# A change to a kernel

A Trainium2 kernel in Tile for eight cores. Each change is traced through the code before it is run; then its result is given, and at the end why.

## The inputs

From the reference program:

~~~python
kernel_name = 'mk_flamingo_gated_d1_seqx_r8_b5b1f0'
~~~

The reference program's inputs, by name, type and shape, before any split over the cores:

~~~text
x: bfloat16 [16, 128, 128]
ctx_1024: bfloat16 [16, 128, 128]
g_xattn: bfloat16 [1]
g_ffn: bfloat16 [1]
L0_xattn_Wq: bfloat16 [128, 128]
L0_xattn_bq: bfloat16 [128]
L0_xattn_qk_b: bfloat16 [128]
L0_xattn_Wv: bfloat16 [128, 128]
L0_xattn_bv: bfloat16 [128]
L0_ffn_Wqkv: bfloat16 [6, 128, 3072]
L0_ffn_q_scale: bfloat16 [6, 64]
L0_ffn_k_scale: bfloat16 [6, 64]
L0_ffn_Wo: bfloat16 [6, 1024, 128]
L0_ffn_ln_g: bfloat16 [6, 128]
L0_ffn_ln_b: bfloat16 [6, 128]
L0_ffn_W1: bfloat16 [6, 128, 682]
L0_ffn_b1: bfloat16 [6, 682]
L0_ffn_W2: bfloat16 [6, 341, 128]
L0_ffn_b2: bfloat16 [6, 128]
~~~

## The kernel

This version passes the check below.

~~~python
import numpy as np
import ml_dtypes
import concourse.bass as bass
from concourse import mybir
F = mybir.dt.float32
B = mybir.dt.bfloat16
AF = mybir.ActivationFunctionType
OP = mybir.AluOpType
AX = mybir.AxisListType
NL, H, T, C = 6, 16, 128, 128
INNER, DI = 1024, 341
LN2 = 0.6931471805599453
ISC = float(1.0 / np.sqrt(128 / 16))
def input_shard_spec():
    ax = ("core_a", "core_b", "hbm")
    return {"x": (ax, None, None), "ctx_1024": (ax, None, None)}
def _tables():
    f = np.arange(32, dtype=np.float64)
    inv_freq = 1.0 / 10000.0 ** (2 * f / 64)
    t = np.arange(T, dtype=np.float64)
    ang = inv_freq[:, None] * t[None, :]
    base = (2 * f + 0.4 * 64) / (1.4 * 64)
    sc = base[:, None] ** ((t[None, :] - 64) / 16.0)
    cos, sin = np.cos(ang), np.sin(ang)
    cq, sq, ck, sk = 8 * cos * sc, 8 * sin * sc, cos / sc, sin / sc
    tab = np.stack([cq, ck, sq, sk], 1)
    tab = np.tile(tab, (4, 1, 1)).astype(np.float32)
    i = np.arange(T)
    ok = (i[None, :] >= i[:, None]) & (i[None, :] <= i[:, None] + 32)
    mask = np.where(ok, 0.0, -1e30).astype(np.float32)
    ident = np.eye(128, dtype=np.float32)
    cent = (np.eye(128) - 1.0 / 128).astype(np.float32)
    ones = np.full((128, 128), 1.0 / 128, np.float32)
    sel = np.zeros((128, 4), np.float32)
    sel[np.arange(128), np.arange(128) // 32] = 1
    cb = np.concatenate([ident, cent, ones, sel, mask], 1).astype(ml_dtypes.bfloat16)
    return tab, cb, ident
HOP = {"pe": 0.20, "dve": 0.14, "act": 0.15, "pool": 0.14}
TBL = 1.28
def pe(cols, n=1):
    return cols / 2050.0 + 0.003 * n
def vps(n):
    return 0.065 + 0.00104 * n
def vbf(n):
    return 0.065 + 0.00052 * n
def ac(n):
    return 0.06 + 0.000833 * n
def po_(n):
    return 0.11 + 0.00208 * n
TB = {"LDG": -0.66, "R": 0.5, "S": -1.3, "T": -0.3, "X": -1.36, "XA": -1.1, "XF": -3.22, "av": 1.97, "ex": -0.86, "exF": 4.55, "exa": -1.63, "exb": -3.37, "fin": -0.14, "fl": 0.7, "ge": -1.24, "h": 2.14, "hb": -4.11, "hh": 4.97, "kr": -2.66, "ln": 3.87, "lnF": 2.72, "lna": -0.0, "lnb": -3.16, "lnc": 0.91, "ltab": 0.5, "mine": 6.0, "mk": 3.16, "mx": -3.46, "o": 3.57, "oT": -1.28, "pT": -5.4, "pc": 5.27, "pf": 5.84, "pln": 2.09, "pm": 5.22, "pn": -6.83, "pox": -1.05, "pqs": -4.42, "proj": -3.56, "pt": -1.85, "ptp": 2.13, "pv": -1.06, "pvF": 1.39, "qk": -3.39, "qks": -2.41, "qv": -3.8, "qvT": -0.92, "qvb": -0.02, "rc": 3.98, "sqF": -0.2, "ss": -1.45, "st": -0.25, "sx": 1.31, "tT": -2.41, "tg": 2.76, "tge": 0.62, "tr": 2.6, "v": -4.97, "va": -0.14, "wo": 2.53, "wqvT": -1.67, "wqvTc": 6.01, "x1T": -4.73, "x1b": 2.44, "xgF": 9.55, "xn": -3.05, "xnF": 5.28, "xsA": 2.04, "xsAb": -3.52, "xsAt": -2.1, "xsFb": 3.94, "xsFt": 2.22, "y": 0.03, "y2b": -3.55, "yx": -5.57}
PEN = {"XA.act": 0.71, "XA.dve": 0.98, "XF.act": 0.01, "XF.dve": 0.22, "kr.dve": 0.12, "kr.pool": -0.32, "mine.act": 0.77, "mine.dve": 0.29, "p.dve": -0.78, "p.pool": -0.46, "qk.act": -0.48, "qk.dve": -0.92, "qvT.act": -0.79, "qvT.dve": 0.44, "sq.act": 1.02, "sq.dve": 0.57, "sq.pool": 0.41, "va.act": -0.42, "va.dve": -0.21, "xgF.dve": 1.04, "xgF.pool": 0.91, "xsAb.act": -0.85, "xsAb.dve": -0.35, "xsAt.act": -0.83, "xsAt.dve": 0.92, "xsFb.act": -0.93, "xsFb.dve": 0.1, "xsFt.act": -0.71, "xsFt.dve": 0.34}
class Op:
    __slots__ = ("eng", "fn", "deps", "table", "alloc", "bias", "idx", "bl", "succ", "start", "end", "on", "uses", "name", "rel", "key", "pen")
class Sched:
    def __init__(self, banks=7):
        self.ops, self.lastw, self.readers = [], {}, {}
        self.banks = banks
        self.tiles = {}
        self.avail = {}
    def op(self, name, eng, reads, writes, fn, table=None, alloc=None, bias=0.0):
        o = Op()
        o.name, o.eng, o.fn, o.table, o.alloc, o.bias = name, eng, fn, table, alloc, bias
        o.deps, o.succ, o.idx = {}, [], len(self.ops)
        o.key = name.rstrip("0123456789")
        o.bias += TB.get(o.key, 0.0)
        o.pen = {e: PEN.get(o.key + "." + e, 0.0) for e in eng}
        o.rel = max([self.avail.get(r, 0.0) for r in reads], default=0.0)
        for r in reads:
            if r in self.lastw:
                o.deps[self.lastw[r].idx] = 1
            self.readers.setdefault(r, []).append(o)
        for w in writes:
            for q in self.readers.get(w, []):
                if q is not o:
                    o.deps[q.idx] = 1
            if w in self.lastw:
                o.deps[self.lastw[w].idx] = 1
            self.lastw[w] = o
            self.readers[w] = []
        o.uses = [r for r in list(reads) + list(writes) if r in self.tiles or r == alloc]
        if alloc is not None:
            self.tiles[alloc] = [0, None]
            o.uses = list(dict.fromkeys(o.uses + [alloc]))
        o.uses = list(dict.fromkeys(o.uses))
        for t in o.uses:
            self.tiles[t][0] += 1
        o.deps = list(o.deps)
        self.ops.append(o)
        return o
    def run(self):
        ops = self.ops
        for o in ops:
            for d in o.deps:
                ops[d].succ.append(o)
        for o in reversed(ops):
            c = min(o.eng.values())
            o.bl = c + max([s.bl + 0.15 for s in o.succ], default=0.0)
        indeg = [len(o.deps) for o in ops]
        ready = [o for o in ops if not indeg[o.idx]]
        free = {"pe": 0.0, "dve": 0.0, "act": 0.0, "pool": 0.0}
        bank_free = {i: 0.0 for i in range(self.banks)}
        left = {t: v[0] for t, v in self.tiles.items()}
        where, lastuse, last = {}, {}, {}
        tstate, pending = "e", 0
        order = []
        n = len(ops)
        done = 0
        self.busy = {k: 0.0 for k in free}
        while done < n:
            best = None
            cand = []
            for o in ready:
                if o.alloc is not None and not bank_free:
                    continue
                for e, c in o.eng.items():
                    if e == "act":
                        if o.table == "e" and tstate == "g":
                            continue
                        if o.table == "g" and tstate != "g":
                            continue
                    est = max(free[e], o.rel)
                    for t in o.uses:
                        u = last.get(t)
                        if u is not None and u[1] != e and u[0] + HOP[u[1]] > est:
                            est = u[0] + HOP[u[1]]
                    for d in o.deps:
                        q = ops[d]
                        t = q.end + (0.0 if (q.on == e == "pe") else HOP[q.on])
                        if t > est:
                            est = t
                    if o.alloc is not None:
                        t = min(bank_free.values())
                        if t > est:
                            est = t
                    cand.append((est, e, c, o))
            if not cand:
                raise RuntimeError("schedule stuck")
            per = {}
            for x in cand:
                k = x[3].idx
                if k not in per or x[0] + x[2] + x[3].pen[x[1]] < per[k][0] + per[k][2] + x[3].pen[per[k][1]]:
                    per[k] = x
            tmin = min(x[0] for x in per.values())
            pick = max((x for x in per.values() if x[0] <= tmin + 0.02), key=lambda x: (x[3].bl + x[3].bias, -x[3].idx))
            est, e, c, o = pick
            if o.table == "LDG":
                pending += 1
                c = TBL if tstate != "g" else 0.0
                o.uses = o.uses
                o.name = "LDG" if c else "NOP"
                tstate = "g"
            o.start, o.end, o.on = est, est + c, e
            free[e] = o.end
            self.busy[e] += c
            if o.alloc is not None:
                b = min(bank_free, key=lambda i: bank_free[i])
                del bank_free[b]
                where[o.alloc] = b
                self.tiles[o.alloc][1] = b
                lastuse[o.alloc] = 0.0
            for t in o.uses:
                left[t] -= 1
                last[t] = (o.end, e)
                lastuse[t] = max(lastuse[t], o.end + HOP[e])
                if left[t] == 0:
                    bank_free[where[t]] = lastuse[t]
            order.append(o)
            if o.table == "g":
                pending -= 1
                if pending == 0:
                    order.append("LDE")
                    free["act"] += TBL
                    self.busy["act"] += TBL
                    tstate = "e"
            ready.remove(o)
            for s in o.succ:
                indeg[s.idx] -= 1
                if not indeg[s.idx]:
                    ready.append(s)
            done += 1
        self.order = order
        return max(o.end for o in ops)
GRP = 2
MKG = 2
BIAS1 = -9.28
AVAIL = {"x_tok": 2.7, "ctx": 3.0, "wqv": 3.3, "brow": 4.0, "gg": 5.0, "qsr": 7.0, "tab": 8.0, "wqkv0": 9.0, "maskt": 12, "lnr": 13, "b1r": 14, "w10": 15, "wo0": 13, "w20": 17}
for _l in range(1, NL):
    for _k, _n in enumerate(("wqkv", "wo", "w1", "w2")):
        AVAIL[f"{_n}{_l}"] = 17 + 7 * (_l - 1) + 3 + _k
def program(S, E):
    def x_attn(b):
        n = f"{b}"
        o = S.op
        o("st6" + n, {"dve": 0.27}, ["x_tok"], ["mv" + n], lambda e: E.bn(b))
        o("lna" + n, {"act": 0.19}, ["mv" + n], ["lta" + n], lambda e: E.ln_a(b), table="e")
        o("exa" + n, {"act": 0.10}, ["lta" + n], ["rs" + n], lambda e: E.ex_a(b), table="e")
        o("xn0" + n, {"dve": 0.22}, ["rs" + n, "mv" + n, "x_tok"], ["xn0" + n], lambda e: E.xn0(b))
        p = "p_t" + n
        o("tr" + n, {"pe": pe(384, 3)}, ["xn0" + n, "x_tok", "ctx"], [p], lambda e: E.tr0(b), alloc=p)
        o("tT" + n, {"dve": 0.27}, [p], ["tT" + n], lambda e: E.tT(b))
        p2 = "p_q" + n
        o("qvb" + n, {"pe": pe(512, 4)}, ["brow", "mv" + n], [p2], lambda e: E.qvb(b), alloc=p2)
        o("qv" + n, {"pe": pe(384, 3)}, ["tT" + n, "wqvT"], [p2], lambda e: E.qv(b))
        o("qvT" + n, {"dve": 0.47, "act": 0.4}, [p2], ["qvT" + n], lambda e: E.qvT(b, e))
        p3 = "p_s" + n
        o("sx" + n, {"pe": pe(128)}, ["qvT" + n], [p3], lambda e: E.sx(b), alloc=p3)
        o("mx" + n, {"dve": 0.40}, [p3], ["nms" + n], lambda e: E.mx(b))
        o("ex" + n, {"act": 0.34}, [p3, "nms" + n], ["pe" + n], lambda e: E.exx(b), table="e")
        o("pn" + n, {"dve": 0.35}, ["pe" + n], ["pn" + n], lambda e: E.pn(b))
        p4 = "p_p" + n
        o("ptp" + n, {"pe": pe(128)}, ["pn" + n], [p4], lambda e: E.ptp(b), alloc=p4)
        o("pT" + n, {"dve": 0.13}, [p4], ["pT" + n], lambda e: E.pT(b))
        p5 = "p_o" + n
        o("pox" + n, {"pe": pe(128)}, ["pT" + n, "qvT" + n], [p5], lambda e: E.pox(b), alloc=p5)
        o("x1b" + n, {"dve": 0.26}, [p5, "tg", "tT" + n], ["x1b" + n], lambda e: E.x1b(b))
        o("x1T" + n, {"dve": 0.26}, [p5, "tg", "tT" + n], ["x1T" + n], lambda e: E.x1T(b))
        p6 = "p_m" + n
        o("pm" + n, {"pe": pe(128)}, ["x1b" + n], [p6], lambda e: E.pm(b), alloc=p6)
        o("sq0" + n, {"act": 0.17}, [p6], ["sq0" + n], lambda e: E.sq0(b))
        o("pv0" + n, {"pe": pe(128)}, ["sq0" + n], [p6], lambda e: E.pv0(b))
        o("lnb" + n, {"act": 0.25}, [p6], ["ltb" + n], lambda e: E.ln_b(b), table="e")
        o("exb" + n, {"act": 0.20}, ["ltb" + n], ["rstd0" + n], lambda e: E.ex_b(b), table="e")
        o("xsA0" + n, {"dve": 0.40}, ["rstd0" + n, p6], ["xsAt" + n, "xsAb" + n], lambda e: E.xs0(b))
        o("X0" + n, {"dve": 0.20}, ["rstd0" + n, p6], ["X" + n], lambda e: E.X0(b))
    def front(b, l):
        n = f"{b}"
        o = S.op
        bi = BIAS1 if b else 0.0
        pu = f"_{l}_{n}"
        for g in range(4):
            G = f"{g}{n}"
            p = f"pqk{g}" + pu
            o("proj" + G, {"pe": pe(512, 16)}, ["xsAt" + n, "xsAb" + n, f"wqkv{l}"], [p], lambda e, g=g, p=p: E.proj(b, l, g, p), alloc=p, bias=bi)
            o("qk" + G, {"act": ac(512), "dve": vps(512)}, [p], ["qk" + G], lambda e, g=g, p=p: E.qk(b, g, p, e), bias=bi)
            o("sq" + G, {"dve": vbf(512), "pool": po_(512), "act": 0.53}, ["qk" + G], ["sq" + G], lambda e, g=g: E.sq(b, g, e), bias=bi)
        ng = E.grp
        for g0 in range(0, 4, ng):
            G = f"{g0}{n}"
            p2 = f"ss{g0}" + pu
            for g in range(g0, g0 + ng):
                o(f"ss{g}{n}", {"pe": pe(70)}, [f"sq{g}{n}"], [p2], lambda e, g=g, p=p2: E.ss(b, g, p), alloc=p2 if g == g0 else None, bias=bi)
            o("fl" + G, {"dve": 0.08}, [p2], ["fl" + G], lambda e, g=g0, p=p2: E.fl(b, g, p), bias=bi)
            o("ln" + G, {"act": 0.11}, ["fl" + G], ["lt" + G], lambda e, g=g0: E.ln_c(b, g), table="e", bias=bi)
            o("ex" + G, {"act": 0.20}, ["lt" + G], ["rr" + G], lambda e, g=g0: E.ex_c(b, g), table="e", bias=bi)
        for hf in range(2):
            p = f"pv{hf}" + pu
            o(f"v{hf}" + n, {"pe": pe(512)}, ["xsAt" + n, "xsAb" + n, f"wqkv{l}"], [p], lambda e, h=hf, p=p: E.vproj(b, l, h, p), alloc=p, bias=bi)
            o(f"va{hf}" + n, {"act": ac(512), "dve": vps(512)}, [p], [f"va{l % 2}{hf}" + n], lambda e, h=hf, p=p: E.va(b, l, h, p, e), bias=bi)
        for g in range(4):
            G = f"{g}{n}"
            p = f"R{g}" + pu
            o("R" + G, {"pe": pe(256, 8)}, [f"rr{g - g % E.grp}{n}"], [p], lambda e, g=g, p=p: E.R(b, g, p), alloc=p, bias=bi)
            o("t0" + G, {"dve": vbf(512)}, [p, "qk" + G], [f"t0{G}"], lambda e, g=g, p=p: E.t0(b, g, p), bias=bi)
            for k in range(2):
                o(f"p12{k}" + G, {"dve": vbf(512), "pool": po_(512)}, [f"t0{G}", f"ltab{l}"], [f"p12{k}" + G], lambda e, g=g, k=k: E.p12(b, l, g, k, e), bias=bi)
            for s in range(2):
                o(f"kr{s}" + G, {"pool": po_(128), "dve": 0.2}, ["p121" + G], [f"kr{s}" + G], lambda e, g=g, s=s: E.kr(b, g, s, e), bias=bi)
    def back(b, l):
        n = f"{b}"
        o = S.op
        bi = BIAS1 if b else 0.0
        pu = f"_{l}_{n}"
        for r in range(4):
            p = f"st{r}" + pu
            o(f"mk{r}" + n, {"pe": pe(512)}, [f"t0{MKG}{n}", "maskt"], [p], lambda e, r=r, p=p: E.mask(p), alloc=p, bias=bi)
        sts = [f"st{r}" + pu for r in range(4)]
        for g in range(4):
            o(f"S{g}" + n, {"pe": pe(512, 16)}, [f"{t}{g}{n}" for t in ("p120", "kr0", "kr1")], sts, lambda e, g=g: E.scores(b, g, sts), bias=bi)
        for r in range(4):
            G = f"{r}{n}"
            p = f"st{r}" + pu
            o("pt" + G, {"act": ac(512)}, [p], ["pt" + G], lambda e, r=r, p=p: E.expo(b, r, p), table="e", bias=bi)
            p2 = f"po{r}" + pu
            o("av" + G, {"pe": pe(260, 4)}, ["pt" + G, f"va{l % 2}{r // 2}{n}"], [p2], lambda e, r=r, p=p2: E.av(b, l, r, p), alloc=p2, bias=bi)
            o("rc" + G, {"dve": 0.09}, [p2], ["rc" + G], lambda e, r=r, p=p2: E.rc(b, l, r, p), bias=bi)
            o("o" + G, {"dve": vps(256)}, [p2, "rc" + G], ["o" + G], lambda e, r=r, p=p2: E.o(b, l, r, p), bias=bi)
            p3 = f"pot{r}" + pu
            o("T" + G, {"pe": pe(256, 2)}, ["o" + G], [p3], lambda e, r=r, p=p3: E.trans(b, r, p), alloc=p3, bias=bi)
            o("oT" + G, {"dve": 0.20, "act": ac(256)}, [p3], ["oT" + G], lambda e, r=r, p=p3: E.oT(b, r, p, e), bias=bi)
        py = "py" + pu
        o("yx" + n, {"pe": pe(512)}, ["oT0" + n, "X" + n], [py], lambda e: E.yx(b, py), alloc=py, bias=bi)
        for r in range(4):
            o(f"wo{r}" + n, {"pe": pe(256, 2)}, [f"oT{r}" + n, f"wo{l}"], [py], lambda e, r=r: E.wo(b, l, r, py), bias=bi)
        cp = {"act": 0.17, "dve": 0.2}
        o("xsFt" + n, cp, [py], ["xsFt" + n], lambda e: E.xst(b, py, 0, e), bias=bi)
        o("xsFb" + n, cp, [py], ["xsFb" + n], lambda e: E.xsb(b, py, 0, e), bias=bi)
        o("XF" + n, cp, [py], ["X" + n], lambda e: E.xres(b, py, e), bias=bi - 3)
        pc = "pc" + pu
        o("pc" + n, {"pe": pe(128)}, ["xsFt" + n, "xsFb" + n], [pc], lambda e: E.pc(b, pc), alloc=pc, bias=bi)
        o("sqF" + n, {"act": 0.16}, [pc], ["sqF" + n], lambda e: E.sqF(b, pc), bias=bi)
        o("pvF" + n, {"pe": pe(128)}, ["sqF" + n], [pc], lambda e: E.pvF(b, pc), bias=bi)
        o("lnF" + n, {"act": 0.25}, [pc], ["ltF" + n], lambda e: E.lnF(b, pc), table="e", bias=bi)
        o("exF" + n, {"act": 0.20}, ["ltF" + n], ["rsF" + n], lambda e: E.exF(b), table="e", bias=bi)
        o("LDG", {"act": TBL}, ["rsF" + n], ["gtab" + n], None, table="LDG", bias=bi)
        o("xnF" + n, {"dve": 0.20}, [pc, "rsF" + n], ["xn2" + n], lambda e: E.xnF(b, pc), bias=bi)
        o("xgF" + n, {"dve": 0.10, "pool": 0.25}, ["xn2" + n, "lnconst"], ["xnF" + n], lambda e: E.xgF(b, l, e), bias=bi)
        ph = [f"ph{k}" + pu for k in range(2)]
        for k in (1, 0):
            o(f"hb{k}" + n, {"pe": pe(384, 3)}, ["b1r", "xsFt" + n], [ph[k]], lambda e, k=k: E.hbias(l, k, ph[k]), alloc=ph[k], bias=bi)
            o(f"h{k}" + n, {"pe": pe(384, 3)}, ["xnF" + n, f"w1{l}"], [ph[k]], lambda e, k=k: E.h(b, l, k, ph[k]), bias=bi)
        o("ge" + n, {"act": 0.37}, [ph[1], "gtab" + n], ["ge" + n], lambda e: E.ge(b, ph[1]), table="g", bias=bi + 5)
        o("hh" + n, {"dve": 0.47}, [ph[0], "ge" + n], ["hh" + n], lambda e: E.hh(b, ph[0]), bias=bi)
        p2 = "py2" + pu
        o("y2b" + n, {"pe": pe(640)}, ["xnF" + n, "X" + n, "lnconst"], [p2], lambda e: E.y2b(b, l, p2), alloc=p2, bias=bi)
        o("y2" + n, {"pe": pe(384, 3)}, ["hh" + n, f"w2{l}"], [p2], lambda e: E.y2(b, l, p2), bias=bi)
        if l < NL - 1:
            o("xsAt" + n, cp, [p2], ["xsAt" + n], lambda e: E.xst(b, p2, 1, e), bias=bi)
            o("xsAb" + n, cp, [p2], ["xsAb" + n], lambda e: E.xsb(b, p2, 1, e), bias=bi)
            o("XA" + n, cp, [p2], ["X" + n], lambda e: E.xres(b, p2, e), bias=bi - 3)
        else:
            o("fin" + n, {"dve": 0.27}, [p2, "x1T" + n, "tg"], ["fin" + n], lambda e: E.fin(b, p2))
    def final(b):
        n = f"{b}"
        p = "pf" + n
        S.op("pf" + n, {"pe": pe(512)}, ["fin" + n], [p], lambda e: E.pf(b, p), alloc=p)
        S.op("mine" + n, {"act": 0.2, "dve": 0.2}, [p], ["mine" + n], lambda e: E.mine(b, p, e))
    o = S.op
    S.avail.update(AVAIL)
    o("wqvT", {"pe": pe(256, 2)}, ["wqv"], ["p_w"], lambda e: E.pw(), alloc="p_w")
    o("wqvTc", {"dve": 0.2}, ["p_w"], ["wqvT"], lambda e: E.wqvTc())
    o("tge", {"act": 0.1}, ["gg"], ["tge"], lambda e: E.tge(), table="e")
    o("tg", {"dve": 0.4}, ["tge"], ["tg"], lambda e: E.tg())
    o("pqs", {"pe": pe(64)}, ["qsr"], ["p_qs"], lambda e: E.pqs(), alloc="p_qs")
    o("qks", {"dve": 0.1}, ["p_qs"], ["qks"], lambda e: E.qks())
    o("pln", {"pe": pe(64)}, ["lnr"], ["p_ln"], lambda e: E.pln(), alloc="p_ln")
    o("lnc", {"dve": 0.17}, ["p_ln"], ["lnconst"], lambda e: E.lnc())
    x_attn(0)
    x_attn(1)
    for l in range(NL):
        for k in range(4):
            o(f"ltab{l}", {"pool": 0.57}, ["qks", "tab"], [f"ltab{l}"] if k == 3 else [f"ltab{l}{k}"], lambda e, l=l, k=k: E.ltab(l, k))
            S.lastw[f"ltab{l}"] = S.ops[-1]
    for l in range(NL):
        for b in range(2):
            front(b, l)
        for b in range(2):
            back(b, l)
    for b in range(2):
        final(b)
def kernel(tc, ins, outs):
    nc = tc.nc
    out = outs[0]
    tab_np, cb_np, id_np = _tables()
    tab_d = nc.inline_tensor(tab_np.reshape(128, 512), name="ropetab")
    cb_d = nc.inline_tensor(cb_np, name="constb")
    idf_d = nc.inline_tensor(id_np, name="identf")
    from contextlib import ExitStack
    es = ExitStack()
    with es:
        P = es.enter_context(tc.sbuf_pool(name="pers", bufs=1))
        PS = es.enter_context(tc.psum_pool(name="ps", bufs=1))
        dma = nc.sync.dma_start
        x_tok = P.tile([128, 2, 128], B, name="x_tok")
        ctx_tok = P.tile([128, 2, 128], B, name="ctx_tok")
        cb = P.tile([128, 388], B, name="cb")
        idf = P.tile([128, 128], F, name="idf")
        tab = P.tile([128, 2, 2, 128], F, name="tab")
        wqv = P.tile([128, 2, 128], B, name="wqv")
        gg = P.tile([128, 2], B, name="gg")
        brow = P.tile([1, 3, 128], B, name="brow")
        qsr = P.tile([12, 2, 4, 32], B, name="qsr")
        lnr = P.tile([12, 128], B, name="lnr")
        b1r = P.tile([1, NL, 2, 384], B, name="b1r")
        b2r = P.tile([1, NL, 128], B, name="b2r")
        maskt = P.tile([128, 128], B, name="maskt")
        wqkv = [P.tile([128, 3072], B, name=f"wqkv{l}") for l in range(NL)]
        wo = [P.tile([128, 8, 128], B, name=f"wo{l}") for l in range(NL)]
        w1 = [P.tile([128, 2, 384], B, name=f"w1{l}") for l in range(NL)]
        w2 = [P.tile([128, 3, 128], B, name=f"w2{l}") for l in range(NL)]
        dma(out=x_tok[:], in_=ins["x"][:, :, :].rearrange("b t c -> t b c"))
        nc.scalar.dma_start(out=cb[:], in_=cb_d[:, 0:388])
        dma(out=ctx_tok[:], in_=ins["ctx_1024"][:, :, :].rearrange("b t c -> t b c"))
        nc.scalar.dma_start(out=wqv[:, 0, :], in_=ins["L0_xattn_Wq"][:, :])
        dma(out=wqv[:, 1, :], in_=ins["L0_xattn_Wv"][:, :])
        for k, n in enumerate(["L0_xattn_bq", "L0_xattn_qk_b", "L0_xattn_bv"]):
            nc.gpsimd.dma_start(out=brow[:, k, :], in_=ins[n][:].unsqueeze(0))
        for k, n in enumerate(["g_xattn", "g_ffn"]):
            nc.gpsimd.dma_start(out=gg[:, k : k + 1], in_=ins[n][:].unsqueeze(0).broadcast_to((128, 1)))
        for k, n in enumerate(["L0_ffn_q_scale", "L0_ffn_k_scale"]):
            for r in range(4):
                (nc.scalar.dma_start if r % 2 else dma)(out=qsr[6 * k : 6 * k + 6, :, r, :], in_=ins[n][:, :].rearrange("l (s f) -> l s f", s=2))
        dma(out=tab[:].rearrange("p a b c -> p (a b c)"), in_=tab_d[:, :])
        nc.gpsimd.memset(b1r[:, :, :, DI:384], 0.0)
        for l in range(NL):
            dma(out=wqkv[l][:], in_=ins["L0_ffn_Wqkv"][l, :, :])
            if l == 0:
                dma(out=maskt[:], in_=cb_d[:, 388:516])
                dma(out=lnr[0:6, :], in_=ins["L0_ffn_ln_g"][:, :])
                dma(out=lnr[6:12, :], in_=ins["L0_ffn_ln_b"][:, :])
                for k in range(2):
                    dma(out=b1r[:, :, k, 0:DI], in_=ins["L0_ffn_b1"][:, k * DI : (k + 1) * DI].unsqueeze(0))
                dma(out=b2r[:], in_=ins["L0_ffn_b2"][:, :].unsqueeze(0))
            dma(out=wo[l][:], in_=ins["L0_ffn_Wo"][l, :, :].rearrange("(k p) c -> p k c", p=128))
            nc.gpsimd.memset(w1[l][:, :, DI:384], 0.0)
            dma(out=w1[l][:, :, 0:DI], in_=ins["L0_ffn_W1"][l, :, :].rearrange("c (k d) -> c k d", k=2))
            dma(out=w2[l][:, 0:2, :], in_=ins["L0_ffn_W2"][l, 0:256, :].rearrange("(k p) c -> p k c", p=128))
            dma(out=w2[l][0 : DI - 256, 2, :], in_=ins["L0_ffn_W2"][l, 256:DI, :])
            if l == 0:
                dma(out=idf[:], in_=idf_d[:, :])
        idb = cb[:, 0:128]
        cent = cb[:, 128:256]
        onesb = cb[:, 256:384]
        sel = cb[:, 384:388]
        maskb = maskt[:]
        onerow = P.tile([1, 128], B, name="onerow")
        nc.vector.memset(onerow[:], 1.0)
        epsc = P.tile([128, 2], F, name="epsc")
        nc.vector.memset(epsc[:, 0:1], 1e-5)
        nc.vector.memset(epsc[:, 1:2], 9 * LN2)
        tge_t = P.tile([128, 2], F, name="tge")
        tg_t = P.tile([128, 2], F, name="tg")
        wqvT_t = P.tile([128, 2, 128], B, name="wqvT")
        qks_t = P.tile([128, 2, 2, 12], B, name="qks")
        lngb = P.tile([128, 12], F, name="lngb")
        ltab_t = [P.tile([128, 2, 4, 128], B, name=f"ltab{l}") for l in range(NL)]
        def pt2(shape, dt, name):
            return [P.tile(shape, dt, name=f"{name}{b}") for b in range(2)]
        def pt24(shape, dt, name):
            return [[P.tile(shape, dt, name=f"{name}{b}{g}") for g in range(4)] for b in range(2)]
        x1T_t = pt2([128, 128], F, "x1T")
        X_t = pt2([128, 128], F, "X")
        xsA = pt2([128, 128], B, "xsA")
        xsF = pt2([128, 128], B, "xsF")
        vaug = [[P.tile([128, 16, 66], B, name=f"va{b}{i}") for i in range(2)] for b in range(2)]
        for b in range(2):
            nc.gpsimd.memset(xsA[b][:], 0.0)
            nc.gpsimd.memset(xsF[b][:], 0.0)
            for i in range(2):
                nc.gpsimd.memset(vaug[b][i][:, :, 64:65], 1.0)
        mine_t = P.tile([128, 2, 128], B, name="mine")
        stats = P.tile([128, NL, 2, 4, 4], F, name="stats")
        st6 = pt2([128, 6], F, "st6")
        mv = pt2([128, 2], F, "mv")
        sc1 = pt2([128, 8], F, "sc1")
        xn0_t = pt2([128, 128], B, "xn0")
        tT_t = pt2([128, 3, 128], B, "tT")
        qvT_t = pt2([128, 3, 128], B, "qvT")
        pe_t = pt2([128, 128], B, "pe")
        pn_t = pt2([128, 128], B, "pn")
        pT_t = pt2([128, 128], B, "pT")
        x1b_t = pt2([128, 128], B, "x1b")
        sqa = pt2([128, 128], B, "sqa")
        ltF_t = pt2([128, 128], F, "ltF")
        rsF_t = pt2([128, 128], F, "rsF")
        xn2_t = pt2([128, 128], B, "xn2")
        xnF_t = pt2([128, 128], B, "xnF")
        ge_t = pt2([128, 3, 128], B, "ge")
        hh_t = pt2([128, 3, 128], B, "hh")
        oTa = pt2([128, 8, 128], B, "oTa")
        qk_t = pt24([128, 2, 2, 128], B, "qk")
        sq_t = pt24([128, 2, 2, 128], B, "sq")
        fl_t = pt2([128, 4, 8], F, "fl")
        lt_t = pt2([128, 4, 8], F, "lt")
        rr_t = pt2([128, 4, 8], B, "rr")
        t0_t = pt24([128, 4, 128], B, "t0")
        p12_t = pt24([128, 2, 4, 128], B, "p12")
        kr_t = pt24([128, 2, 128], B, "kr")
        pts_t = pt24([128, 4, 128], B, "pts")
        o_t = pt24([128, 4, 64], B, "o")
        mm = nc.tensor.matmul
        tt = nc.vector.tensor_tensor
        act = nc.scalar.activation
        V = nc.vector
        ENG = {"dve": nc.vector, "pool": nc.gpsimd}
        def copy(e, dst, src):
            if e == "act":
                return nc.scalar.copy(dst, src)
            return ENG[e].tensor_copy(dst, src)
        live = {}
        bank_of = {}
        def al(name, shape, dt=F):
            t = PS.tile(shape, dt, name=name, tag=f"bank{bank_of[name]}")
            live[name] = t
            return t
        class E:
            pairs = False
            nb = 2
            grp = GRP
            def pw(self):
                t = al("p_w", [128, 2, 128], B)
                for k in range(2):
                    nc.tensor.transpose(t[:, k, :], wqv[:, k, :], idb)
            def wqvTc(self):
                V.tensor_copy(wqvT_t[:], live["p_w"][:])
            def tge(self):
                act(tge_t[:], gg[:], AF.Exp, scale=2.0)
            def tg(self):
                V.tensor_scalar(tge_t[:], tge_t[:], 1.0, None, OP.add)
                V.reciprocal(tge_t[:], tge_t[:])
                V.tensor_scalar(tg_t[:], tge_t[:], -2.0, 1.0, OP.mult, OP.add)
            def pqs(self):
                t = al("p_qs", [128, 2, 12])
                for s in range(2):
                    mm(t[:, s, :], qsr[:, s, :, :].rearrange("p r f -> p (r f)"), idb[0:12, 0:12], start=True, stop=True)
            def qks(self):
                V.tensor_copy(qks_t[:, 0], live["p_qs"][:])
                V.tensor_copy(qks_t[:, 1, 0], live["p_qs"][:, 0])
                V.tensor_scalar(qks_t[:, 1, 1], live["p_qs"][:, 1], -1.0, None, OP.mult)
            def pln(self):
                nc.tensor.transpose(al("p_ln", [128, 12], B)[:], lnr[:], idb[0:12, 0:12])
            def lnc(self):
                V.tensor_copy(lngb[:], live["p_ln"][:])
            def ltab(self, l, i):
                s, k = i // 2, i % 2
                nc.gpsimd.tensor_tensor(
                    ltab_t[l][:, s, 2 * k : 2 * k + 2, :],
                    tab[:, s, k, :].unsqueeze(1).broadcast_to((128, 2, 128)),
                    qks_t[:, s, :, 6 * k + l : 6 * k + l + 1].broadcast_to((128, 2, 128)),
                    OP.mult,
                )
            def bn(self, b):
                V.bn_stats(st6[b][:], x_tok[:, b, :])
                V.bn_aggr(mv[b][:], st6[b][:])
            def ln_a(self, b):
                act(sc1[b][:, 0:1], mv[b][:, 1:2], AF.Ln, bias=epsc[:, 0:1])
            def ex_a(self, b):
                act(sc1[b][:, 1:2], sc1[b][:, 0:1], AF.Exp, scale=-0.5)
            def xn0(self, b):
                V.tensor_scalar(xn0_t[b][:], x_tok[:, b, :], mv[b][:, 0:1], sc1[b][:, 1:2], OP.subtract, OP.mult)
            def tr0(self, b):
                t = al(f"p_t{b}", [128, 3, 128], B)
                nc.tensor.transpose(t[:, 1, :], ctx_tok[:, b, :], idb)
                nc.tensor.transpose(t[:, 0, :], x_tok[:, b, :], idb)
                nc.tensor.transpose(t[:, 2, :], xn0_t[b][:], idb)
            def tT(self, b):
                V.tensor_copy(tT_t[b][:], live[f"p_t{b}"][:])
            def qvb(self, b):
                t = al(f"p_q{b}", [128, 3, 128])
                mm(t[:, 0, :], brow[:, 0, :], onerow[:], start=True, stop=False)
                mm(t[:, 0, :], brow[:, 1, :], onerow[:], start=False, stop=False)
                mm(t[:, 1, :], brow[:, 2, :], onerow[:], start=False, stop=False)
                mm(t[:, 2, :], onerow[:], brow[:, 2, :], start=False, stop=False)
            def qv(self, b):
                t, tT = live[f"p_q{b}"], tT_t[b]
                mm(t[:, 0, :], wqvT_t[:, 0, :], tT[:, 2, :], start=False, stop=False)
                mm(t[:, 1, :], wqvT_t[:, 1, :], tT[:, 1, :], start=False, stop=False)
                mm(t[:, 2, :], tT[:, 1, :], wqvT_t[:, 1, :], start=False, stop=True)
            def qvT(self, b, e):
                copy(e, qvT_t[b][:], live[f"p_q{b}"][:])
            def sx(self, b):
                mm(al(f"p_s{b}", [128, 128])[:], qvT_t[b][:, 0, :], qvT_t[b][:, 1, :], start=True, stop=True)
            def mx(self, b):
                V.reduce_max(sc1[b][:, 2:3], live[f"p_s{b}"][:], axis=AX.X)
                V.tensor_scalar(sc1[b][:, 3:4], sc1[b][:, 2:3], -ISC, None, OP.mult)
            def exx(self, b):
                act(pe_t[b][:], live[f"p_s{b}"][:], AF.Exp, scale=ISC, bias=sc1[b][:, 3:4], accum_out=sc1[b][:, 4:5])
            def pn(self, b):
                V.reciprocal(sc1[b][:, 5:6], sc1[b][:, 4:5])
                V.tensor_scalar(pn_t[b][:], pe_t[b][:], sc1[b][:, 5:6], None, OP.mult)
            def ptp(self, b):
                nc.tensor.transpose(al(f"p_p{b}", [128, 128], B)[:], pn_t[b][:], idb)
            def pT(self, b):
                V.tensor_copy(pT_t[b][:], live[f"p_p{b}"][:])
            def pox(self, b):
                mm(al(f"p_o{b}", [128, 128])[:], qvT_t[b][:, 2, :], pT_t[b][:], start=True, stop=True)
            def x1b(self, b):
                V.scalar_tensor_tensor(x1b_t[b][:], live[f"p_o{b}"][:], tg_t[:, 0:1], tT_t[b][:, 0, :], OP.mult, OP.add)
            def x1T(self, b):
                V.scalar_tensor_tensor(x1T_t[b][:], live[f"p_o{b}"][:], tg_t[:, 0:1], tT_t[b][:, 0, :], OP.mult, OP.add)
            def pm(self, b):
                mm(al(f"p_m{b}", [128, 2, 128])[:, 0, :], cent, x1b_t[b][:], start=True, stop=True)
            def sq0(self, b):
                act(sqa[b][:], live[f"p_m{b}"][:, 0, :], AF.Square)
            def pv0(self, b):
                mm(live[f"p_m{b}"][:, 1, :], onesb, sqa[b][:], start=True, stop=True)
            def ln_b(self, b):
                act(ltF_t[b][:], live[f"p_m{b}"][:, 1, :], AF.Ln, bias=epsc[:, 0:1])
            def ex_b(self, b):
                act(rsF_t[b][:], ltF_t[b][:], AF.Exp, scale=-0.5)
            def xs0(self, b):
                d, r = live[f"p_m{b}"][:, 0, :], rsF_t[b]
                tt(xsA[b][0:64, :], d[0:64, :], r[0:64, :], OP.mult)
                tt(xsA[b][64:128, 1:128], d[64:128, 0:127], r[64:128, 0:127], OP.mult)
            def X0(self, b):
                tt(X_t[b][:], live[f"p_m{b}"][:, 0, :], rsF_t[b][:], OP.mult)
            def proj(self, b, l, g, p):
                t = al(p, [128, 2, 2, 128])
                for k in range(2):
                    for s in range(2):
                        for r in range(4):
                            o = 1024 * k + 64 * (4 * r + g) + 32 * s
                            mm(t[32 * r : 32 * r + 32, k, s, :], wqkv[l][:, o : o + 32], xsA[b][:], start=True, stop=True)
            def qk(self, b, g, p, e):
                copy(e, qk_t[b][g][:], live[p][:])
            def sq(self, b, g, e):
                if e == "act":
                    act(sq_t[b][g][:], qk_t[b][g][:], AF.Square)
                else:
                    ENG[e].tensor_tensor(sq_t[b][g][:], qk_t[b][g][:], qk_t[b][g][:], OP.mult)
            def ss(self, b, g, p):
                t = al(p, [128, GRP, 8]) if g % GRP == 0 else live[p]
                for k in range(2):
                    for s in range(2):
                        mm(t[:, g % GRP, 4 * k : 4 * k + 4], sq_t[b][g][:, k, s, :], sel, start=(s == 0), stop=(s == 1))
            def fl(self, b, g, p):
                V.tensor_scalar(fl_t[b][:, g : g + GRP, :], live[p][:], 1e-24, None, OP.max)
            def ln_c(self, b, g):
                act(lt_t[b][:, g : g + GRP, :], fl_t[b][:, g : g + GRP, :], AF.Ln, scale=float(2**18))
            def ex_c(self, b, g):
                act(rr_t[b][:, g : g + GRP, :], lt_t[b][:, g : g + GRP, :], AF.Exp, scale=-0.5, bias=epsc[:, 1:2])
            def vproj(self, b, l, h, p):
                t = al(p, [128, 8, 64])
                mm(t[:].rearrange("p a b -> p (a b)"), xsA[b][:], wqkv[l][:, 2048 + 512 * h : 2560 + 512 * h], start=True, stop=True)
            def va(self, b, l, h, p, e):
                copy(e, vaug[b][l % 2][:, 8 * h : 8 * h + 8, 0:64], live[p][:])
            def R(self, b, g, p):
                t, rr = al(p, [128, 2, 128], B), rr_t[b][:, g, :]
                for k in range(2):
                    for r in range(4):
                        nc.tensor.transpose(t[32 * r : 32 * r + 32, k, :], rr[:, 4 * k + r : 4 * k + r + 1].broadcast_to((128, 32)), idb)
            def t0(self, b, g, p):
                tt(t0_t[b][g][:].rearrange("p (k s) t -> p k s t", k=2), qk_t[b][g][:], live[p][:].unsqueeze(2).broadcast_to((128, 2, 2, 128)), OP.mult)
            def p12(self, b, l, g, k, e):
                ks = slice(2 * k, 2 * k + 2)
                ENG[e].tensor_tensor(p12_t[b][g][:, :, ks, :], t0_t[b][g][:, ks, :].unsqueeze(1).broadcast_to((128, 2, 2, 128)), ltab_t[l][:, :, ks, :], OP.mult)
            def kr(self, b, g, s, e):
                p = p12_t[b][g]
                ENG[e].tensor_tensor(kr_t[b][g][:, s, :], p[:, 0, 2 + s, :], p[:, 1, 3 - s, :], OP.add)
            def mask(self, p):
                t = al(p, [128, 4, 128])
                mm(t[:], idb, maskb.unsqueeze(1).broadcast_to((128, 4, 128)), start=True, stop=False)
            def scores(self, b, g, ps):
                q, kr = p12_t[b][g], kr_t[b][g]
                for i, (s, src) in enumerate(((0, q[:, 0, 0, :]), (1, q[:, 0, 1, :]), (0, q[:, 1, 1, :]), (1, q[:, 1, 0, :]))):
                    for r, p in enumerate(ps):
                        sl = slice(32 * r, 32 * r + 32)
                        mm(live[p][:, g, :], kr[sl, s, :], src[sl, :], start=False, stop=(i == 3 and g == 3))
            def expo(self, b, r, p):
                act(pts_t[b][r][:], live[p][:], AF.Exp)
            def av(self, b, l, r, p):
                t = al(p, [128, 4, 66])
                for g in range(4):
                    mm(t[:, g, 0:65], pts_t[b][r][:, g, :], vaug[b][l % 2][:, 4 * r + g, 0:65], start=True, stop=True)
            def rc(self, b, l, r, p):
                V.reciprocal(stats[:, l, b, r, :], live[p][:, :, 64])
            def o(self, b, l, r, p):
                tt(o_t[b][r][:], live[p][:, :, 0:64], stats[:, l, b, r, :].unsqueeze(2).broadcast_to((128, 4, 64)), OP.mult)
            def trans(self, b, r, p):
                t = al(p, [128, 2, 128], B)
                for c in range(2):
                    nc.tensor.transpose(t[:, c, :], o_t[b][r][:, 2 * c : 2 * c + 2, :].rearrange("p a b -> p (a b)"), idb)
            def oT(self, b, r, p, e):
                copy(e, oTa[b][:, 2 * r : 2 * r + 2, :], live[p][:])
            def yx(self, b, p):
                mm(al(p, [128, 128])[:], idf[:], X_t[b][:], start=True, stop=False)
            def wo(self, b, l, r, p):
                for c in range(2):
                    mm(live[p][:], wo[l][:, 2 * r + c, :], oTa[b][:, 2 * r + c, :], start=False, stop=(r == 3 and c == 1))
            def xst(self, b, p, w, e):
                copy(e, (xsF[b], xsA[b])[w][0:64, :], live[p][0:64, :])
            def xsb(self, b, p, w, e):
                copy(e, (xsF[b], xsA[b])[w][64:128, 1:128], live[p][64:128, 0:127])
            def xres(self, b, p, e):
                copy(e, X_t[b][:], live[p][:])
            def pc(self, b, p):
                mm(al(p, [128, 2, 128])[:, 0, :], cent, xsF[b][:], start=True, stop=True)
            def sqF(self, b, p):
                act(sqa[b][:], live[p][:, 0, :], AF.Square)
            def pvF(self, b, p):
                mm(live[p][:, 1, :], onesb, sqa[b][:], start=True, stop=True)
            def lnF(self, b, p):
                act(ltF_t[b][:], live[p][:, 1, :], AF.Ln, bias=epsc[:, 0:1])
            def exF(self, b):
                act(rsF_t[b][:], ltF_t[b][:], AF.Exp, scale=-0.5)
            def xnF(self, b, p):
                tt(xn2_t[b][:], live[p][:, 0, :], rsF_t[b][:], OP.mult)
            def xgF(self, b, l, e):
                ENG[e].tensor_scalar(xnF_t[b][:], xn2_t[b][:], lngb[:, l : l + 1], lngb[:, 6 + l : 7 + l], OP.mult, OP.add)
            def hbias(self, l, k, p):
                t = al(p, [128, 3, 128])
                for c in range(3):
                    cs = slice(128 * c, 128 * c + 128)
                    mm(t[:, c, :], b1r[:, l, k, cs], onerow[:], start=(c == 0), stop=False)
            def h(self, b, l, k, p):
                for c in range(3):
                    cs = slice(128 * c, 128 * c + 128)
                    mm(live[p][:, c, :], w1[l][:, k, cs], xnF_t[b][:], start=False, stop=(c == 2))
            def ge(self, b, p):
                act(ge_t[b][:], live[p][:], AF.Gelu)
            def hh(self, b, p):
                tt(hh_t[b][:], live[p][:], ge_t[b][:], OP.mult)
            def y2b(self, b, l, p):
                t = al(p, [128, 128])
                mm(t[:], idf[:], X_t[b][:], start=True, stop=False)
                mm(t[:], b2r[:, l, :], onerow[:], start=False, stop=False)
            def y2(self, b, l, p):
                for c in range(3):
                    kk = 128 if c < 2 else DI - 256
                    mm(live[p][:], w2[l][0:kk, c, :], hh_t[b][0:kk, c, :], start=False, stop=(c == 2))
            def fin(self, b, p):
                V.scalar_tensor_tensor(ltF_t[b][:], live[p][:], tg_t[:, 1:2], x1T_t[b][:], OP.mult, OP.add)
            def pf(self, b, p):
                nc.tensor.transpose(al(p, [128, 128])[:], ltF_t[b][:], idf[:])
            def mine(self, b, p, e):
                copy(e, mine_t[:, b, :], live[p][:])
        em = E()
        S = Sched()
        program(S, em)
        S.run()
        for k, v in S.tiles.items():
            bank_of[k] = v[1]
        with tc.manual_schedule(engines={mybir.EngineType.PE, mybir.EngineType.Activation, mybir.EngineType.DVE, mybir.EngineType.Pool}):
            nc.scalar.preload_act_table_set("natural_log_exp_and_others")
            warm = PS.tile([128, 512], F, name="warm", tag="bank7")
            pe_t_end = 3.0
            for o in S.order:
                if o != "LDE" and o.on == "pe":
                    gap = o.start - pe_t_end
                    while gap > 0.18:
                        n = 256 if gap > 0.3 else 128
                        mm(warm[:, 0:n], idb, cb[:, 0:n], start=True, stop=True)
                        gap -= n / 2050.0 + 0.03
                    pe_t_end = o.end
                if o == "LDE":
                    nc.scalar.preload_act_table_set("natural_log_exp_and_others")
                elif o.name == "LDG":
                    nc.scalar.preload_act_table_set("gelu_and_others")
                elif o.name != "NOP":
                    o.fn(o.on)
        every = P.tile([128, 8, 2, 128], B, name="every")
        with tc.collective(replica_groups=[list(range(8))], shared_outs=[every[:]], sems=1) as cc:
            (recv,) = cc.sems
            cc.remote_dma_broadcast_einops(
                every[:].rearrange("p r b c -> p r (b c)"), mine_t[:].rearrange("p b c -> p (b c)"), remote_sem=recv, repeat="R p f -> S p R f"
            )
            cc.wait_inc(recv, 16, acquire=[every[:]])
        nc.sync.dma_start(out=out[:, :, :].rearrange("(r b) t c -> t r b c", b=2), in_=every[:])
~~~

## The check

Each version is built for the chip and then run in the instruction-level simulator with its race detector on. The run must end, and the outputs must be finite and agree with the reference within bounds. A version can fail by a data race, a semaphore race, a deadlock, NaN or inf, wrong values, a read of memory that it has not written, or a refusal by the build. The simulator fills memory that was never written with NaN and refuses most reads of bytes that still belong to an earlier tile. Tile gives a tile its slot at its first write; tiles of one tag take their slots in the order in which the code first writes them, while other ready work may be reordered; a deadlock over slots is found when the kernel is built.

## Change 1, to the kernel above

~~~diff
--- before.py
+++ after.py
@@ -35,10 +35,12 @@
     sel[np.arange(128), np.arange(128) // 32] = 1
     cb = np.concatenate([ident, cent, ones, sel, mask], 1).astype(ml_dtypes.bfloat16)
     return tab, cb, ident
-HOP = {"pe": 0.20, "dve": 0.14, "act": 0.15, "pool": 0.14}
+HOP = {"pe": {"pe": 0.0, "dve": 0.20, "act": 0.20, "pool": 0.20}, "dve": {"pe": 0.17, "dve": 0.13, "act": 0.15, "pool": 0.155}}
+HOP["act"] = {"pe": 0.18, "dve": 0.15, "act": 0.145, "pool": 0.155}
+HOP["pool"] = {"pe": 0.18, "dve": 0.15, "act": 0.15, "pool": 0.13}
 TBL = 1.28
 def pe(cols, n=1):
-    return cols / 2050.0 + 0.003 * n
+    return cols / 1945.0
 def vps(n):
     return 0.065 + 0.00104 * n
 def vbf(n):
@@ -46,9 +48,9 @@
 def ac(n):
     return 0.06 + 0.000833 * n
 def po_(n):
-    return 0.11 + 0.00208 * n
-TB = {"LDG": -0.66, "R": 0.5, "S": -1.3, "T": -0.3, "X": -1.36, "XA": -1.1, "XF": -3.22, "av": 1.97, "ex": -0.86, "exF": 4.55, "exa": -1.63, "exb": -3.37, "fin": -0.14, "fl": 0.7, "ge": -1.24, "h": 2.14, "hb": -4.11, "hh": 4.97, "kr": -2.66, "ln": 3.87, "lnF": 2.72, "lna": -0.0, "lnb": -3.16, "lnc": 0.91, "ltab": 0.5, "mine": 6.0, "mk": 3.16, "mx": -3.46, "o": 3.57, "oT": -1.28, "pT": -5.4, "pc": 5.27, "pf": 5.84, "pln": 2.09, "pm": 5.22, "pn": -6.83, "pox": -1.05, "pqs": -4.42, "proj": -3.56, "pt": -1.85, "ptp": 2.13, "pv": -1.06, "pvF": 1.39, "qk": -3.39, "qks": -2.41, "qv": -3.8, "qvT": -0.92, "qvb": -0.02, "rc": 3.98, "sqF": -0.2, "ss": -1.45, "st": -0.25, "sx": 1.31, "tT": -2.41, "tg": 2.76, "tge": 0.62, "tr": 2.6, "v": -4.97, "va": -0.14, "wo": 2.53, "wqvT": -1.67, "wqvTc": 6.01, "x1T": -4.73, "x1b": 2.44, "xgF": 9.55, "xn": -3.05, "xnF": 5.28, "xsA": 2.04, "xsAb": -3.52, "xsAt": -2.1, "xsFb": 3.94, "xsFt": 2.22, "y": 0.03, "y2b": -3.55, "yx": -5.57}
-PEN = {"XA.act": 0.71, "XA.dve": 0.98, "XF.act": 0.01, "XF.dve": 0.22, "kr.dve": 0.12, "kr.pool": -0.32, "mine.act": 0.77, "mine.dve": 0.29, "p.dve": -0.78, "p.pool": -0.46, "qk.act": -0.48, "qk.dve": -0.92, "qvT.act": -0.79, "qvT.dve": 0.44, "sq.act": 1.02, "sq.dve": 0.57, "sq.pool": 0.41, "va.act": -0.42, "va.dve": -0.21, "xgF.dve": 1.04, "xgF.pool": 0.91, "xsAb.act": -0.85, "xsAb.dve": -0.35, "xsAt.act": -0.83, "xsAt.dve": 0.92, "xsFb.act": -0.93, "xsFb.dve": 0.1, "xsFt.act": -0.71, "xsFt.dve": 0.34}
+    return 0.115 + 0.00195 * n
+TB = {"LDG": -0.3, "R": 7.56, "S": 2.93, "T": 0.87, "X": -5.47, "XA": 2.12, "XF": -2.93, "av": -0.12, "ex": -1.45, "exF": -1.98, "exa": -0.19, "exb": 4.61, "fin": -0.51, "fl": 0.7, "ge": -0.44, "h": 4.55, "hb": -2.92, "hh": -2.29, "kr": -6.86, "ln": -1.94, "lnF": 1.23, "lna": 5.95, "lnb": -4.34, "lnc": 1.25, "ltab": -3.29, "mine": 0.24, "mk": -0.16, "mx": -5.2, "o": 3.57, "oT": 3.25, "p": -0.67, "pT": 0.6, "pc": 2.88, "pf": 1.96, "pln": -7.32, "pm": 1.69, "pn": -0.87, "pox": -3.13, "pqs": -0.83, "proj": -0.9, "pt": 2.25, "ptp": 6.24, "pv": -3.3, "pvF": -6.31, "qk": -7.14, "qks": 3.08, "qv": -4.34, "qvT": 2.54, "qvb": -0.37, "rc": 3.98, "sq": -0.15, "sqF": -7.85, "ss": -2.01, "st": 1.46, "sx": -2.23, "t": 1.18, "tT": -6.15, "tg": 1.25, "tge": 1.27, "tr": 5.81, "v": -4.97, "va": 0.39, "wo": 2.14, "wqvT": -2.87, "wqvTc": 4.84, "x1T": -4.12, "x1b": -0.29, "xgF": -0.79, "xn": -1.86, "xnF": -0.44, "xsA": 3.98, "xsAb": 0.21, "xsAt": 0.48, "xsFb": 1.36, "xsFt": 0.3, "y": 0.33, "y2b": -2.06, "yx": -3.27}
+PEN = {"XA.act": -0.59, "XA.dve": 0.61, "XF.act": -0.76, "XF.dve": -0.97, "kr.dve": 0.42, "kr.pool": 0.06, "mine.act": -0.64, "mine.dve": 0.69, "oT.act": -0.47, "oT.dve": -0.8, "p.dve": -0.35, "p.pool": 0.56, "qk.act": -0.91, "qk.dve": -0.76, "qvT.act": 0.43, "qvT.dve": -0.52, "sq.act": 1.16, "sq.dve": 0.57, "sq.pool": -0.1, "va.act": -0.26, "va.dve": -0.45, "xgF.dve": -0.63, "xgF.pool": -0.41, "xsAb.act": 1.11, "xsAb.dve": -0.9, "xsAt.act": 1.14, "xsAt.dve": 0.34, "xsFb.act": 0.35, "xsFb.dve": 1.04, "xsFt.act": -0.62, "xsFt.dve": 0.9}
 class Op:
     __slots__ = ("eng", "fn", "deps", "table", "alloc", "bias", "idx", "bl", "succ", "start", "end", "on", "uses", "name", "rel", "key", "pen")
 class Sched:
@@ -121,11 +123,11 @@
                     est = max(free[e], o.rel)
                     for t in o.uses:
                         u = last.get(t)
-                        if u is not None and u[1] != e and u[0] + HOP[u[1]] > est:
-                            est = u[0] + HOP[u[1]]
+                        if u is not None and u[1] != e and u[0] + HOP[u[1]][e] > est:
+                            est = u[0] + HOP[u[1]][e]
                     for d in o.deps:
                         q = ops[d]
-                        t = q.end + (0.0 if (q.on == e == "pe") else HOP[q.on])
+                        t = q.end + HOP[q.on][e]
                         if t > est:
                             est = t
                     if o.alloc is not None:
@@ -149,6 +151,8 @@
                 o.uses = o.uses
                 o.name = "LDG" if c else "NOP"
                 tstate = "g"
+            if e == "pe" and est > free[e] + 0.03:
+                c += 0.1
             o.start, o.end, o.on = est, est + c, e
             free[e] = o.end
             self.busy[e] += c
@@ -161,7 +165,7 @@
             for t in o.uses:
                 left[t] -= 1
                 last[t] = (o.end, e)
-                lastuse[t] = max(lastuse[t], o.end + HOP[e])
+                lastuse[t] = max(lastuse[t], o.end + HOP[e]["pe"])
                 if left[t] == 0:
                     bank_free[where[t]] = lastuse[t]
             order.append(o)
@@ -182,7 +186,7 @@
         return max(o.end for o in ops)
 GRP = 2
 MKG = 2
-BIAS1 = -9.28
+BIAS1 = -7.4
 AVAIL = {"x_tok": 2.7, "ctx": 3.0, "wqv": 3.3, "brow": 4.0, "gg": 5.0, "qsr": 7.0, "tab": 8.0, "wqkv0": 9.0, "maskt": 12, "lnr": 13, "b1r": 14, "w10": 15, "wo0": 13, "w20": 17}
 for _l in range(1, NL):
     for _k, _n in enumerate(("wqkv", "wo", "w1", "w2")):
@@ -238,7 +242,7 @@
             G = f"{g0}{n}"
             p2 = f"ss{g0}" + pu
             for g in range(g0, g0 + ng):
-                o(f"ss{g}{n}", {"pe": pe(70)}, [f"sq{g}{n}"], [p2], lambda e, g=g, p=p2: E.ss(b, g, p), alloc=p2 if g == g0 else None, bias=bi)
+                o(f"ss{g}{n}", {"pe": 0.085}, [f"sq{g}{n}"], [p2], lambda e, g=g, p=p2: E.ss(b, g, p), alloc=p2 if g == g0 else None, bias=bi)
             o("fl" + G, {"dve": 0.08}, [p2], ["fl" + G], lambda e, g=g0, p=p2: E.fl(b, g, p), bias=bi)
             o("ln" + G, {"act": 0.11}, ["fl" + G], ["lt" + G], lambda e, g=g0: E.ln_c(b, g), table="e", bias=bi)
             o("ex" + G, {"act": 0.20}, ["lt" + G], ["rr" + G], lambda e, g=g0: E.ex_c(b, g), table="e", bias=bi)
@@ -254,7 +258,7 @@
             for k in range(2):
                 o(f"p12{k}" + G, {"dve": vbf(512), "pool": po_(512)}, [f"t0{G}", f"ltab{l}"], [f"p12{k}" + G], lambda e, g=g, k=k: E.p12(b, l, g, k, e), bias=bi)
             for s in range(2):
-                o(f"kr{s}" + G, {"pool": po_(128), "dve": 0.2}, ["p121" + G], [f"kr{s}" + G], lambda e, g=g, s=s: E.kr(b, g, s, e), bias=bi)
+                o(f"kr{s}" + G, {"pool": po_(128), "dve": 0.135}, ["p121" + G], [f"kr{s}" + G], lambda e, g=g, s=s: E.kr(b, g, s, e), bias=bi)
     def back(b, l):
         n = f"{b}"
         o = S.op
@@ -278,7 +282,7 @@
             o("T" + G, {"pe": pe(256, 2)}, ["o" + G], [p3], lambda e, r=r, p=p3: E.trans(b, r, p), alloc=p3, bias=bi)
             o("oT" + G, {"dve": 0.20, "act": ac(256)}, [p3], ["oT" + G], lambda e, r=r, p=p3: E.oT(b, r, p, e), bias=bi)
         py = "py" + pu
-        o("yx" + n, {"pe": pe(512)}, ["oT0" + n, "X" + n], [py], lambda e: E.yx(b, py), alloc=py, bias=bi)
+        o("yx" + n, {"pe": 0.135}, ["oT0" + n, "X" + n], [py], lambda e: E.yx(b, py), alloc=py, bias=bi)
         for r in range(4):
             o(f"wo{r}" + n, {"pe": pe(256, 2)}, [f"oT{r}" + n, f"wo{l}"], [py], lambda e, r=r: E.wo(b, l, r, py), bias=bi)
         cp = {"act": 0.17, "dve": 0.2}
@@ -293,7 +297,7 @@
         o("exF" + n, {"act": 0.20}, ["ltF" + n], ["rsF" + n], lambda e: E.exF(b), table="e", bias=bi)
         o("LDG", {"act": TBL}, ["rsF" + n], ["gtab" + n], None, table="LDG", bias=bi)
         o("xnF" + n, {"dve": 0.20}, [pc, "rsF" + n], ["xn2" + n], lambda e: E.xnF(b, pc), bias=bi)
-        o("xgF" + n, {"dve": 0.10, "pool": 0.25}, ["xn2" + n, "lnconst"], ["xnF" + n], lambda e: E.xgF(b, l, e), bias=bi)
+        o("xgF" + n, {"dve": 0.223, "pool": 0.4}, ["xn2" + n, "lnconst"], ["xnF" + n], lambda e: E.xgF(b, l, e), bias=bi)
         ph = [f"ph{k}" + pu for k in range(2)]
         for k in (1, 0):
             o(f"hb{k}" + n, {"pe": pe(384, 3)}, ["b1r", "xsFt" + n], [ph[k]], lambda e, k=k: E.hbias(l, k, ph[k]), alloc=ph[k], bias=bi)
@@ -301,7 +305,7 @@
         o("ge" + n, {"act": 0.37}, [ph[1], "gtab" + n], ["ge" + n], lambda e: E.ge(b, ph[1]), table="g", bias=bi + 5)
         o("hh" + n, {"dve": 0.47}, [ph[0], "ge" + n], ["hh" + n], lambda e: E.hh(b, ph[0]), bias=bi)
         p2 = "py2" + pu
-        o("y2b" + n, {"pe": pe(640)}, ["xnF" + n, "X" + n, "lnconst"], [p2], lambda e: E.y2b(b, l, p2), alloc=p2, bias=bi)
+        o("y2b" + n, {"pe": 0.2}, ["xnF" + n, "X" + n, "lnconst"], [p2], lambda e: E.y2b(b, l, p2), alloc=p2, bias=bi)
         o("y2" + n, {"pe": pe(384, 3)}, ["hh" + n, f"w2{l}"], [p2], lambda e: E.y2(b, l, p2), bias=bi)
         if l < NL - 1:
             o("xsAt" + n, cp, [p2], ["xsAt" + n], lambda e: E.xst(b, p2, 1, e), bias=bi)
@@ -709,7 +713,7 @@
                     while gap > 0.18:
                         n = 256 if gap > 0.3 else 128
                         mm(warm[:, 0:n], idb, cb[:, 0:n], start=True, stop=True)
-                        gap -= n / 2050.0 + 0.03
+                        gap -= n / 1945.0 + 0.02
                     pe_t_end = o.end
                 if o == "LDE":
                     nc.scalar.preload_act_table_set("natural_log_exp_and_others")
~~~

### Trace

1. The diff, hunk by hunk.
 - `HOP` becomes a table indexed by producer and consumer engine. Costs `pe`, `po_` change. Host-side model only.
 - `TB`, `PEN` get new values; `"oT.act"`, `"oT.dve"` gain penalties. These alter op priority and engine choice.
 - In `run`, the tile-use estimate uses `HOP[u[1]][e]` and the dependency estimate `HOP[q.on][e]`; a PE op after a gap costs 0.1 more; `lastuse` uses `HOP[e]["pe"]`.
 - `BIAS1` goes from -9.28 to -7.4.
 - Costs of `ss`, `kr` on DVE, `yx`, `xgF`, `y2b` change.
 - The filler loop subtracts `n / 1945.0 + 0.02`, which alters the number of matmuls into `warm` (tag `bank7`).
 No shape, AP, tile or semaphore call changes. Emission order, bank numbers and engine assignment may all change.

2. Does the new `HOP` have every key? Engines are pe, dve, act, pool; the four rows each hold those four keys. `u[1]`, `q.on` and `e` are always one of them. `t = q.end + HOP["pe"]["pe"]` equals q.end, matching the old special case. No KeyError.

3. Does every engine choice have legal operands? `pool` appears as an option only in `sq`, `p12`, `kr`, `ltab`, `xgF`. Their operands are `qk_t`, `sq_t`, `t0_t`, `p12_t`, `kr_t`, `ltab_t`, `tab`, `qks_t`, `xn2_t`, `xnF_t`, `lngb`, all SBUF from `P`. The Trainium skill's PSUM page says GpSimd cannot touch PSUM; no such op has a PSUM operand. PSUM readers with a choice of engine (`qvT`, `qk`, `va`, `oT`, `xst`, `xsb`, `xres`, `mine`) offer act and dve only. PEN only selects among these, so this holds for any order.

4. Banks. An alloc op is a candidate only if `bank_free` is non-empty, and a bank returns only when `left[t] == 0`, after the last user of the old tile was appended to `order`. So in the emitted code every access to the old tile of tag `bank{b}` precedes the first write to the new one, whatever the times say. Live tiles never share a bank; `warm` has bank 7 and `banks=7` uses 0 to 6. No slot cycle arises from the emission.

5. Can `run` raise "schedule stuck"? State "g" blocks table "e" ops until `ge`. With `st0..st3` of batch 1 holding four banks for `pt`, and `pc` of batch 0 held until `xnF`, two banks are left for `ph1` and `ph0`; `ge` then runs on `ph1` and "LDE" follows. A different danger is seven banks held by `mk` of both batches while `R3` needs one. `mk` is released after `t0` of group 2, so this depends on priorities. The outcome cannot be settled by hand; the numbers look like the outcome of a search over `run`, which would have met this exception. It stays a small risk.

6. Activation tables. "LDG" sets "g" and increments `pending`; "e" ops are refused while "g"; "LDE" is appended straight after the last `ge`. Copy and Square sit in every set according to the Trainium skill's ScalarE page. The ACT order is that of `order`, so each Ln, Exp and Gelu finds its set.

7. Declared dependencies against real buffers, since the new order may use any freedom left.
 - `sqa`: `sq0` writes it as "sq0", `sqF` as "sqF". `sqF` follows py, which follows proj, xsA, exb, lnb and `pv0`. Closed by that chain.
 - `rsF_t`: X0 reads it as "rstd0"; `exF` rewrites it as "rsF". `yx` reads "X", and `exF` is downstream of `yx`. Closed.
 - `ltF_t`: `fin` writes it after `y2`, downstream of `exF`. Closed.
 - Names such as "sq00" collide between `x_attn` and `front`; a collision only adds edges.
 - `kr` reads `p[:, 0, 2 + s, :]` and `p[:, 1, 3 - s, :]`, both in the k=1 half, declared "p121". Closed.
 - `S` declares p120, kr0, kr1. Closed.
 - `vaug[b][l % 2]` is "va{l % 2}{hf}{n}", WAR tracked. Closed.

8. `ltab` is different. Its writes are `[f"ltab{l}"] if k == 3 else [f"ltab{l}{k}"]`, and afterwards `S.lastw[f"ltab{l}"] = S.ops[-1]`. The op k=3 writes "ltab{l}" and so depends on lastw, which is k=2. But k=2 writes "ltab{l}2", which has no earlier writer, so it does not depend on k=1. `p12` depends on k=3 only. Ops k=0 and k=1 have no successors: their `bl` is only 0.57. They are emitted when Pool has nothing more urgent.

9. What would a late k=0 or k=1 do? `ltab(l, i)` with i=0,1 writes s=0, column pairs 0:2 and 2:4. `p12` k reads `ltab_t[l][:, :, ks, :]`, both s. If emitted before them it would read unwritten SBUF, hence NaN. So the question is timing in `run` for layer 0.

10. Pool in the model: `tab` gives rel 8.0. Twelve ops k=2,3 over six layers outrank the rest: 8.0 + 12 × 0.57 = 14.84. Then l0 k0 at 14.84 and l0 k1 at 15.41, ties broken by lowest idx.
 First `p121` of batch 0: st6 2.7, tr about 4.4, tT end 5.03, qv 5.5, qvT 6.17, mx 7.11, ex 7.6, pn 8.1, pox 9.1, x1b 9.57, pm 9.9, pv0 10.62, exb 11.4, xsA 11.97, proj0 12.5, qk1 about 13.56, sq1 about 14, then ss, fl, ln, ex, R, t0: about 2.3 more, so p121 near 16.3. That is later than 15.41. The added 0.1 per PE gap and the longer hops into PE push `p12` later than in the old model, while `ltab` keeps its times.

11. What could delay k0, k1? `sq` on Pool costs 0.115 + 0.00195 × 512 = 1.11 and PEN is now -0.1, against 0.331 + 0.57 on DVE. One early `sq1` on Pool at about 13.7 would end at 14.8, moving k1 to about 16.5; but it delays ss, and with it p121, to about 17.1. A second `sq` on Pool in that window, from batch 1 say, could put k1 behind p121. So the margin is about half a microsecond to one, and not enforced.

12. Later layers: the remaining ten k=0,1 ops need 5.7 of idle Pool time during layer 0, whose back half has almost no Pool work apart from `xgF`. Layer 1 comes many microseconds later. These are likely in time.

13. Filler: `gap` falls each trip, so the loop ends; `warm` is written by PE only, and `cb` is written by DMA. Different counts alter nothing read.

14. Weighing. Operands, banks, tables and all but one buffer hold in any order. The riskiest access is `p12` on `ltab_t[0]`, unprotected for k=0 and k=1; by the hand times `tab` at 8.0 places those writes ahead of the first `p12`, and the slower PE model widens the distance. If that failed, NaN would come first. The forecast is a pass, with that reservation.

Verdict before the run: it passes the check (chance of passing: 66 in 100).

### Result

The version read memory that it had not written, or went out of bounds.

~~~text
concourse.bass_interp.WorkerFailure: Worker process crashed during simulation: 1 (exit code 1), 2 (exit code 1), 3 (exit code 1), 4 (exit code 1), 5 (exit code 1), 6 (exit code 1), 7 (exit code 1), 8 (exit code 1)
Worker 1 raised RuntimeError: Attempt to read data for sbuf tensor ltab0_210 (id: 50) accessed memory that's partially uninitialized
(The other workers' errors are in this exception's `raised`, and on stderr.)
~~~

## Trying a fix

Step 8 found it: `ltab0_210` is `ltab_t[0]`, whose k=0 and k=1 writes no `p12` waits for. The new costs let one fall behind a read. Naming `ltab{l}` in every write chains all four, whatever the priorities.

~~~diff
--- before.py
+++ after.py
@@ -333,5 +333,5 @@
     for l in range(NL):
         for k in range(4):
-            o(f"ltab{l}", {"pool": 0.57}, ["qks", "tab"], [f"ltab{l}"] if k == 3 else [f"ltab{l}{k}"], lambda e, l=l, k=k: E.ltab(l, k))
+            o(f"ltab{l}", {"pool": 0.57}, ["qks", "tab"], [f"ltab{l}"], lambda e, l=l, k=k: E.ltab(l, k))
             S.lastw[f"ltab{l}"] = S.ops[-1]
     for l in range(NL):
~~~

Each write of `ltab{l}` now depends on the one before, so `p12`, which depends on the last, is emitted after all four in every layer. The tile contents and operands stay as they were. The risk is the changed order on Pool, which shifts the choice of engines and banks and might end in "schedule stuck", or uncover another undeclared dependency. The other names checked out, so another undeclared dependency is unlikely. Chance of passing: 89 in 100.

The patched version passed the check.

The passing run confirms that the one-line patch removes the refused read. It did not test which retuned number set the fault off, and the patched version was not run on a chip. The patch cures the fault but adds more order than needed: each `p12` waits for all four quarters and reads two, and in the model each table write waits for the one before. The line `S.lastw[f"ltab{l}"] = S.ops[-1]` is now redundant.

## Why change 1 failed

The rule comes from the code: emission follows `order`, and only declared edges keep a reader of an SBUF buffer behind its writer there. The passing kernel had the same gap, protected only by the order its constants happened to give. A chip would be harmed: `p12` would multiply by whatever those SBUF bytes held, the table write following in program order.

The trace in hindsight. Steps 8 and 9 found the missing edge; step 14 dismissed it on step 10's hand times. A half-microsecond margin in a rough simulation cannot replace an edge when the change rewrites that simulation's constants.

Step 14's "slower PE model" is partly false: `pe(512, 16)` falls from about 0.298 to 0.263. Step 10's claim that `p12` moves later while `ltab` keeps its times, and step 14's widened distance, do not hold as a forecast of the order: a read of `ltab_t[0]` was emitted before one of its writes.

Step 11 compared one `sq` without its old cost. With penalties, Pool against DVE was 1.585 against 0.901; it is now 1.013 against 0.901. A DVE lag of about 0.11 now sends `sq` to Pool, formerly about 0.68. On Pool, k=0 and k=1, with a `bl` of 0.57, lose to a ready `sq` with a long chain behind it under either bias of `ltab`, the old 0.5 or the new -3.29. The smaller gap between Pool and DVE for `sq` is a likely contributor; no run separated the retuned numbers.

Steps 9 and 14 expected NaN; the simulator refused the read itself. Step 5's stuck-schedule doubt is answered for this version, since simulation started, and for the patched version, which passed. Step 6 credits the ScalarE page with Square in every set; the page's filler list names relu, copy, identity and abs, so that part is unsupported, though it has no bearing on this fault.

To carry over. When a change retunes priorities or costs of a list scheduler that fixes emission order, check that a declared edge, or a chain of them, leads to each op from the writer of every slice it reads, and treat a missing path as a fault rather than estimating the order by hand.
